# A change to a kernel

A Trainium2 kernel in raw Bass. Each change is traced through the code before it is run; then its result is given, and at the end why.

## The inputs

From the reference program:

~~~python
kernel_name = 'mk_conv_preact_d1_conv_nchw64_r2_933e22'
~~~

The reference program's inputs, by name, type and shape:

~~~text
x: float32 [4, 32, 128, 128]
L0_conv_qw: float32 [32, 32, 3, 3]
L0_conv_qb: float32 [32]
L0_conv_kw: float32 [32, 32, 3, 3]
L0_conv_kb: float32 [32]
L0_conv_vw: float32 [32, 32, 3, 3]
L0_conv_vb: float32 [32]
L0_conv_gq: float32 [128]
L0_conv_bq: float32 [128]
L0_conv_gk: float32 [128]
L0_conv_bk: float32 [128]
L0_conv_gv: float32 [128]
L0_conv_bv: float32 [128]
L0_conv_bias_table: float32 [225, 8]
L0_conv_proj_w: float32 [128, 128]
L0_conv_proj_b: float32 [128]
L0_conv_c1w: float32 [32, 32, 3, 3]
L0_conv_c1b: float32 [32]
L0_conv_c2w: float32 [32, 32, 3, 3]
L0_conv_c2b: float32 [32]
~~~

## The kernel

This version passes the check below. Parts that the changes do not touch are left out, as marked.

~~~python
from contextlib import ExitStack
import numpy as np
import concourse.bass as bass
from concourse import mybir
F32 = mybir.dt.float32
F16 = mybir.dt.float16
BF16 = mybir.dt.bfloat16
ALU = mybir.AluOpType
ACT = mybir.ActivationFunctionType
AX = mybir.AxisListType
P = 128
B, C, IMG = 4, 32, 128
WIN = 16
TS = WIN // 2
TOK = TS * TS
E = 4 * C
HEADS = 8
HD = E // HEADS
HP = HEADS // 2
NROW = IMG // WIN
NWIN = IMG // WIN
PAIRS = NROW * NWIN // 2
G = IMG // 2
NT = G * G
HROWS = WIN + 2
HALF = TS + 1
NPAIR = NWIN // 2
QKV = 3 * E
VW = 2 * HD + 1
GN_EPS = 1e-5
LN_EPS = 1e-5
# ... lines 32 to 47 stand in the diff
        def psum(name, shape, dt=F32):
            return ctx.enter_context(nc.psum_tensor(name, shape, dt))
        def sem(name):
            return ctx.enter_context(nc.semaphore(name))
        y_ps = [psum(f"y_ps{i}", [P, 512]) for i in range(2)]
        t_ps = psum("t_ps", [P, 2, 2, P])
        s_ps = psum("s_ps", [P, 2, 512])
        pt_ps = psum("pt_ps", [P, HP, P])
        o_bank = psum("o_bank", [P, 512])
        o_ps = o_bank[:, 0:HP * 2 * VW].rearrange("p (h w d) -> p h w d", h=HP, w=2)
        ox_ps = psum("ox_ps", [P, 512])
# ... lines 59 to 72 stand in the diff
        w1s = sb("w1s", [P, 4, P])
        w2s = sb("w2s", [P, 4, P])
        w1_hi = sb("w1_hi", [P, 4, P], F16)
        w1_lo = sb("w1_lo", [P, 4, P], F16)
        w2_hi = sb("w2_hi", [P, 4, P], F16)
        w2_lo = sb("w2_lo", [P, 4, P], F16)
        A_VEC, A_PROJ, A_C1, A_C2 = 3, 11, 12, 13
        amax = sb("amax", [P, 14])
        amax_all = sb("amax_all", [P, 14])
# ... lines 82 to 93 left out
        sw = sb("sw", [P, 3])
# ... lines 95 to 106 left out
        xr = sb("xr", [P, G, G])
# ... lines 108 to 110 left out
        h_hi = sb("h_hi", [P, G + 1, G + 1], F16)
        h_lo = sb("h_lo", [P, G + 1, G + 1], F16)
        xf = [sb(f"xf{i}", [P, 512]) for i in range(T2N)]
        xs = [sb(f"xs{i}", [P, NPAIR, 2, HALF * 2 * TS]) for i in range(2)]
        xnf = [sb(f"xnf{i}", [P, NPAIR, 2, HALF * 2 * TS]) for i in range(2)]
        x_hi = [sb(f"x_hi{i}", [P, NPAIR, 2, HALF * 2 * TS], F16) for i in range(2)]
        x_lo = [sb(f"x_lo{i}", [P, NPAIR, 2, HALF * 2 * TS], F16) for i in range(2)]
        ot = [sb(f"ot{i}", [P, 512]) for i in range(2)]
# ... lines 119 to 134 left out
        loaded_qkv = sem("loaded_qkv")
        loaded_consts = sem("loaded_consts")
        zeroed = sem("zeroed")
        amax_done = sem("amax_done")
        w_scaled = sem("w_scaled")
        w_hi_done = sem("w_hi_done")
# ... lines 141 to 146 stand in the diff
        h_split = sem("h_split")
        xr_hi_done = sem("xr_hi_done")
        xr_split = sem("xr_split")
        xf_biased = sem("xf_biased")
        xr_summed = sem("xr_summed")
        setup_dve = sem("setup_dve")
# ... lines 153 to 164 left out
        xr_begun = sem("xr_begun")
# ... lines 166 to 168 left out
        xhi_done = sem("xhi_done")
# ... lines 170 to 179 left out
        qkt_done = sem("qkt_done")
        scores_done = sem("scores_done")
        biased = sem("biased")
# ... lines 183 to 186 left out
        pt_copied = sem("pt_copied")
# ... lines 188 to 191 left out
        ot_copied = sem("ot_copied")
        proj_done = sem("proj_done")
        xr_added = sem("xr_added")
# ... lines 195 to 202 left out
        y_ready = sem("y_ready")
        stored = sem("stored")
# ... lines 205 to 207 left out
        def head(b, step, last=None):
            for i in HEAD:
                step(i, b * PAIRS, b * (PAIRS // 2), b * NROW, b * (NROW // 2), 0, b, last=last)
        def steps(e, b, step, followed):
            for i in range(HEAD.stop, PAIRS + 5):
                step(i, b * PAIRS, b * (PAIRS // 2), b * NROW, b * (NROW // 2), 0, b, followed)
        def rows_of(t, z):
            return t[:, :, z, 2 * TS * (1 - z):2 * TS * (TS + 1 - z)]
# ... lines 216 to 222 left out
        proj_bank = [[s_ps[:, w, 256:512] for w in range(2)] for r in range(6)]
        proj_bank += [[ox_ps[:, 0:256], t_bank[:, 0:256]], [ox_ps[:, 0:256], pt_bank[:, 0:256]]]
# ... lines 225 to 234 left out
            for b in range(B):
                image(b, b < B - 1)
        def has(n):
            return 0 <= n < PAIRS
        block = ctx.enter_context(nc.Block())
        @block.sync
# ... lines 241 to 248 stand in the diff
                    cols = slice(NT // 4 * k, NT // 4 * (k + 1))
                    sp.dma_start(xst[:, cols], x_al[b, :, cols]).then_inc(loaded_xst[k], 16)
            def row(b, r):
                if r >= 2:
                    sp.wait_ge(xn_done, b * NROW + r)
                else:
# ... lines 255 to 281 stand in the diff
        def _(v):
            n = [0]
            def link(ins):
                n[0] += 1
                ins.then_inc(setup_dve, 1)
                v.wait_ge(setup_dve, n[0])
            v.memset(neg_half[:, :], -0.5).then_inc(xr_begun, 1)
            v.memset(wait_slot[:, :], 0.0).then_inc(xn_done, 1)
            v.memset(q_aff[:, :, :], 0.0)
            v.memset(xn_aff[:, :], 0.0).then_inc(xr_added, ADD0)
            v.memset(pbias[:, :], 0.0).then_inc(y_ready, 1)
            v.memset(up[:, :], 0.0).then_inc(stored, 16)
# ... lines 294 to 297 left out
            def spread(n, lo, hi):
                v.wait_ge(spread_pe, 2 * n + 1)
                v.tensor_reduce(top[0:hi - lo, :], t_ps[0:hi - lo, 0, 0, :], AX.X, ALU.max).then_inc(topped, 1)
                v.wait_ge(topped, n + 1)
                v.tensor_scalar(top_diag[0:hi - lo, 0:hi - lo], idf[0:hi - lo, 0:hi - lo], top[0:hi - lo, 0:1], None,
# ... lines 303 to 317 stand in the diff
            link(v.tensor_scalar(cw[:, :], sw[:, :], XN_UP, None, ALU.mult))
            for t in range(3):
                cols = slice(E * t, E * (t + 1))
                v.tensor_scalar(bst[:, cols], bst[:, cols], cw[:, t:t + 1], None, ALU.mult).then_inc(bias_scaled, 1)
            link(v.tensor_tensor(eps_y[:, :], cw[:, :], cw[:, :], ALU.mult))
            def low_weights():
                for t in range(3):
                    cols = slice(E * t, E * (t + 1))
                    v.wait_ge(w_hi_done, t + 1)
                    v.scalar_tensor_tensor(w_lo[:, :, cols], wst[:, :, cols], sw[:, t:t + 1], w_hi[:, :, cols],
                                           ALU.mult, ALU.subtract).then_inc(weights_ready, 1)
            def qk_scales():
                for par in range(2):
                    v.tensor_scalar(q_aff[:, par, :], vec[:, GQ:BQ + 1], vec[:, EVEN + par:EVEN + par + 1], SCALE,
                                    ALU.mult, ALU.mult)
                    v.tensor_scalar(k_aff[:, par, :], vec[:, GK:BK + 1], vec[:, EVEN2 + par:EVEN2 + par + 1], None,
                                    ALU.mult)
                link(v.tensor_scalar(eps_y[:, :], eps_y[:, :], LN_EPS, None, ALU.mult))
            def largest():
                v.wait_ge(loaded_consts, 16 * 4)
                v.tensor_reduce(amax[:, A_PROJ:A_PROJ + 1], projw[:, :, :], AX.XY, ALU.max, apply_absolute_value=True)
                v.tensor_reduce(amax[:, A_C1:A_C1 + 1], w1s[:, :, :], AX.XY, ALU.max, apply_absolute_value=True)
                v.tensor_reduce(amax[:, A_C2:A_C2 + 1], w2s[:, :, :], AX.XY, ALU.max, apply_absolute_value=True).then_inc(
                    amax_done, 1)
            def conv_scales():
                spread(1, A_PROJ, A_C2 + 1)
                a_vec = lambda k: amax_all[:, A_VEC + k:A_VEC + k + 1]
                v.tensor_scalar(wtop[:, :], amax_all[:, A_C1:A_C2 + 1], 1e-15, None, ALU.max)
                link(v.scalar_tensor_tensor(vb[:, 0:1], a_vec(GV), LN_BOUND, a_vec(BV), ALU.mult, ALU.add))
# ... lines 347 to 362 left out
                v.tensor_scalar(pbias[:, :], pt_ps[:, 0, 0:1], vec[:, PB:PB + 1], up[:, 0:1], ALU.add, ALU.mult).then_inc(
                    c_scales, 1)
                v.wait_ge(c_scales, 1)
            def low_conv_weights():
                for j, (w, hi, lo) in enumerate(((w1s, w1_hi, w1_lo), (w2s, w2_hi, w2_lo))):
                    v.wait_ge(c_hi_done, j + 1)
                    v.scalar_tensor_tensor(lo[:, :, :], w[:, :, :], w_up[:, j:j + 1], hi[:, :, :], ALU.mult,
                                           ALU.subtract).then_inc(c_scaled, 1)
# ... lines 371 to 376 left out
            def moments(b):
                v.wait_ge(gn_chain, b * 7 + 1)
                v.tensor_copy(wait_slot[:, :], vec[:, 0:1])
                v.bn_aggr(gmv[:, :], gst[:, :, :]).then_inc(gn_dve, 1)
            def mean_scale(b):
# ... lines 382 to 384 left out
                v.tensor_tensor(gm[:, 1:2], gmv[:, 0:1], gm[:, 0:1], ALU.subtract).then_inc(gn_chain, 1)
                v.wait_ge(gn_chain, b * 7 + 3)
                v.scalar_tensor_tensor(gm[:, 2:3], gm[:, 1:2], gm[:, 1:2], gmv[:, 1:2], ALU.mult, ALU.add).then_inc(
                    gn_dve, 1)
            def variance(b):
                v.wait_ge(gn_pe, b * 2 + 2)
                v.tensor_scalar(gm[:, 3:4], t_ps[:, 0, 0, 0:1], GN_EPS, None, ALU.add).then_inc(gn_dve, 1)
            def row_scales(b):
                v.wait_ge(gn_pool, b + 1)
                v.tensor_scalar(xn_aff[:, 0:1], gm[:, 4:5], XN_UP, None, ALU.mult).then_inc(gn_chain, 1)
                v.wait_ge(gn_chain, b * 7 + 4)
                v.scalar_tensor_tensor(xn_aff[:, 1:2], gm[:, 0:1], -1.0, xn_aff[:, 0:1], ALU.mult, ALU.mult).then_inc(
                    xn_scales, 1)
            def start_scales(b):
                v.tensor_tensor(gm[:, 7:8], gm[:, 4:5], up[:, 0:1], ALU.mult).then_inc(gn_chain, 1)
                v.wait_ge(gn_chain, b * 7 + 5)
                v.tensor_tensor(gm[:, 5:6], gm[:, 0:1], gm[:, 7:8], ALU.mult).then_inc(gn_chain, 1)
                v.wait_ge(gn_chain, b * 7 + 6)
                v.tensor_tensor(gm[:, 6:7], pbias[:, :], gm[:, 5:6], ALU.subtract).then_inc(gn_chain, 1)
                v.wait_ge(gn_chain, b * 7 + 7)
            def row(r, r0):
                v.wait_ge(xn_raw, r0 + (r + 1))
                t = xnf[r % 2][:, :, :, :].rearrange("p m z (n t) -> p (m z n) t", t=2 * TS)
                v.memset(t[0:C, :, 0:2], 0.0)
                v.memset(t[3 * C:4 * C, :, 2 * TS - 2:2 * TS], 0.0).then_inc(xn_done, 1)
            def low(b, t):
                rows = slice(T1R * t, T1R * (t + 1))
                v.wait_ge(gelu_done, b * T1N + (t + 1))
                v.tensor_scalar(h_hi[:, rows, :], hst[t % 6][:, :, :], up[:, 1:2], None, ALU.mult).then_inc(
                    h_hi_done, 1)
                v.wait_ge(h_hi_done, b * T1N + (t + 1))
                v.scalar_tensor_tensor(h_lo[:, rows, :], hst[t % 6][:, :, :], up[:, 1:2], h_hi[:, rows, :],
                                       ALU.mult, ALU.subtract).then_inc(h_split, 1)
            def border(b, done, zeros):
                v.wait_ge(h_split, b * T1N + done)
                for h in (h_hi, h_lo):
                    if done == T1N:
                        rows, edge = slice(T1R * BORDER1, G + 1), h[0:64, G:G + 1, :]
                    else:
                        rows, edge = slice(0, T1R * BORDER1), h[64:128, 0:1, :]
                    ins = v.memset(edge, 0.0)
                ins.then_inc(h_rows, 1)
                v.wait_ge(h_rows, b * 2 + zeros)
                for h in (h_hi, h_lo):
                    for q in range(4):
                        out_of = 0 if q % 2 else G
                        ins = v.memset(h[32 * q:32 * q + 32, rows, out_of:out_of + 1], 0.0)
                ins.then_inc(h_border, 1)
            def step(i, p0, h0, r0, rr0, row0, b=None, followed=False, last=None):
                if followed and i == PAIRS - 2:
                    mean_scale(b + 1)
                if followed and i == PAIRS - 1:
                    variance(b + 1)
                if followed and i == PAIRS + 1:
                    for r in range(2):
                        row(r, (b + 1) * NROW)
                if has(i + 5):
# ... lines 442 to 449 left out
                    v.tensor_copy(wait_slot[:, :], vec[:, 0:1])
# ... lines 451 to 453 left out
                if last is not None and i == HEAD.start:
                    for t in range(BORDER1, T1N):
                        low(last, t)
                    border(last, T1N, 2)
                if last is not None:
                    for t in result_in.get(i, ()):
                        sum_input(last, t)
                        result(last, t)
                if has(i):
                    v.wait_ge(scores_done, p0 + (i + 1))
                    if i >= 4:
                        v.wait_ge(ptr_done, p0 + (i - 3))
                    v.tensor_tensor(sc[i % 4][:, :, :, :].rearrange("p (a h) k w -> p a (h k w)", a=2),
                                    s_ps[:, :, 0:256], biasS[:, :, :], ALU.add).then_inc(biased, 1)
                if has(i):
                    v.wait_ge(biased, p0 + (i + 1))
                    if i >= 2:
# ... lines 471 to 476 stand in the diff
                    if m >= 2:
                        v.wait_ge(pv_done, p0 + (m - 1))
                    v.tensor_copy(pt[m % 2][:, :, :], pt_ps[:, :, :]).then_inc(pt_copied, 1)
                if i % 4 == 1 and 2 <= (i + 11) // 4 < NROW:
                    row((i + 11) // 4, r0)
                if has(i - 3):
# ... lines 483 to 488 left out
                    for par in range(2):
                        q = slice(64 * par, 64 * par + 64)
                        ins = v.tensor_tensor(
                            on[m % 4][q, :, :, :],
                            o_ps[q, :, :, HD * par:HD * (par + 1)].rearrange("p h w d -> p w h d"),
                            rs[m % 2][q, :, :].rearrange("p h w -> p w h").unsqueeze(3).to_broadcast(
# ... lines 495 to 514 stand in the diff
                    if i == PAIRS - 4:
                        moments(b + 1)
                for t in low_in.get(i, ()):
                    low(b, t)
                if followed and i == PAIRS - 1:
                    row_scales(b + 1)
                    start_scales(b + 1)
            def sum_input(b, t):
                v.wait_ge(xf_biased, b * T2N + (t + 1))
                v.scalar_tensor_tensor(xf[t][:, :], xr[:, T2R * t:T2R * (t + 1), :].rearrange("p i j -> p (i j)"),
                                       x_down[:, 0:1], xf[t][:, :], ALU.mult, ALU.add).then_inc(xr_summed, 1)
            def result(b, t):
                v.wait_ge(c2_done, b * T2N + (t + 1))
                v.wait_ge(xr_summed, b * T2N + (t + 1))
                v.scalar_tensor_tensor(xf[t][:, :], c2_bank[t], y_down[:, 1:2], xf[t][:, :], ALU.mult,
                                       ALU.add).then_inc(y_ready, 1)
            def image(b, followed):
                steps(v, b, step, followed)
                low(b, 9)
                border(b, BORDER1, 1)
                if followed:
                    head(b + 1, step, b)
                else:
# ... lines 538 to 540 left out
                    for t in range(T2N):
# ... lines 542 to 551 left out
            row(0, 0)
            row(1, 0)
# ... lines 554 to 560 left out
        def _(pool):
            for t in v_bd:
                pool.memset(t[:, :, :, :], 0.0)
            for t in x_hi + x_lo:
                pool.memset(t[:, :, 0, 0:2 * TS], 0.0)
                pool.memset(t[:, :, 1, 2 * TS * TS:2 * TS * HALF], 0.0)
            for t in (xr_hi, xr_lo):
                for k in (0, G + 1):
                    pool.memset(t[:, k:k + 1, :], 0.0)
# ... lines 570 to 576 stand in the diff
            pool.wait_ge(zeroed, 2)
            pool.wait_ge(bias_scaled, 3)
            n = [0]
            def bias_link(ins):
# ... lines 581 to 590 stand in the diff
            def low(r, z, p0, r0, first=False):
                pool.wait_ge(xhi_done, (r0 + r) * 2 + z + 1)
                if r >= 2 or not first:
                    pool.wait_ge(conv_done, p0 + (4 * r - 4))
                pool.tensor_tensor(rows_of(x_lo[r % 2], z), rows_of(xnf[r % 2], z), rows_of(x_hi[r % 2], z),
                                   ALU.subtract).then_inc(xlo_done, 1)
            def split(b, r):
                pool.wait_ge(xr_hi_done, b * NROW + (r + 1))
                rows = slice(TS * r + 1, TS * (r + 1) + 1)
                pool.tensor_tensor(xr_lo[:, rows, 1:G + 1], xr[:, TS * r:TS * (r + 1), :], xr_hi[:, rows, 1:G + 1],
                                   ALU.subtract).then_inc(xr_split, 1)
            def step(i, p0, h0, r0, rr0, row0, b=None, followed=False, last=None):
                if has(i + 5):
# ... lines 604 to 608 left out
                    pool.tensor_tensor(ln_ve[j][:, :], ln_mv[j][:, :, 1], eps_y[:, :], ALU.add)
                    pool.tensor_scalar(ln_nm[j][:, :], ln_mv[j][:, :, 0], -1.0, None, ALU.mult).then_inc(
# ... lines 611 to 615 left out
                    pool.tensor_tensor(ln_nr[j][:, :], ln_nm[j][:, :], ln_rs[j][:, :], ALU.mult).then_inc(
                        ln_scales, 1)
                    pool.tensor_tensor(ln_vs[j][:, 0, :], vec[:, WIN0:WIN1 + 1],
                                       ln_rs[j][:, 2:3].to_broadcast([P, 2]), ALU.mult)
                    pool.wait_ge(ln_scales, p0 + (m + 1))
                    pool.tensor_tensor(ln_vs[j][:, 1, :], vec[:, WIN0:WIN1 + 1],
                                       ln_nr[j][:, 2:3].to_broadcast([P, 2]), ALU.mult).then_inc(ln_v_scales, 1)
                if has(i):
                    pool.wait_ge(maxed, p0 + (i + 1))
                    pool.tensor_tensor(sc[i % 4][:, :, :, :], sc[i % 4][:, :, :, :],
                                       mx[i % 2][:, :, :].unsqueeze(2).to_broadcast([P, HP, TOK, 2]),
                                       ALU.subtract).then_inc(shifted, 1)
# ... lines 628 to 649 left out
        def _(act):
            act.wait_ge(w_scaled, 1)
            for t in range(3):
                cols = slice(E * t, E * (t + 1))
                act.activation(w_hi[:, :, cols], wst[:, :, cols], ACT.Identity, scale=sw[:, t:t + 1]).then_inc(
                    w_hi_done, 1)
            act.wait_ge(zeroed, 2)
            def row(r, r0, rr0, first=False):
                act.wait_ge(loaded_xs[r % 2], (rr0 + (r // 2 + 1)) * 16)
                if not first:
                    act.wait_ge(xlo_done, (r0 + (r - 1)) * 2)
                act.activation(xnf[r % 2][:, :, :, :], xs[r % 2][:, :, :, :], ACT.Identity, scale=xn_aff[:, 0:1],
                               bias=xn_aff[:, 1:2]).then_inc(xn_raw, 1)
            def high(r, z, p0, r0, first=False):
                act.wait_ge(xn_done, r0 + (r + 1) + 1)
                if r >= 2 or not first:
                    act.wait_ge(conv_done, p0 + (4 * r - 4))
                act.activation(rows_of(x_hi[r % 2], z), rows_of(xnf[r % 2], z), ACT.Copy).then_inc(xhi_done, 1)
            def gelu(b, t, src, **scaled):
                act.activation(hst[t % 6][:, :, :], src, ACT.Gelu, **scaled).then_inc(gelu_done, 1)
# ... lines 670 to 676 left out
            def split(b, r):
                act.wait_ge(xr_added, b * NROW + (r + 1) + ADD0)
                act.activation(xr_hi[:, TS * r + 1:TS * (r + 1) + 1, 1:G + 1], xr[:, TS * r:TS * (r + 1), :],
                               ACT.Copy).then_inc(xr_hi_done, 1)
            def start_xr(k):
                act.activation(xr[:, G // 4 * k:G // 4 * (k + 1), :].rearrange("p i j -> p (i j)"),
                               xst[:, NT // 4 * k:NT // 4 * (k + 1)],
                               ACT.Identity, scale=gm[:, 7:8], bias=gm[:, 6:7]).then_inc(xr_begun, 1)
            def step(i, p0, h0, r0, rr0, row0, b=None, followed=False, last=None):
                if i % 4 == 0 and i >= 8:
                    r = (i - 8) // 4
                    act.wait_ge(ot_done, p0 + (4 * r + 4))
                    if r >= 2:
                        act.wait_ge(proj_done, r0 + (r - 1))
                    act.activation(ot[r % 2][:, :], ox_ps[:, :], ACT.Copy).then_inc(ot_copied, 1)
# ... lines 692 to 695 left out
                if i % 2 == 0 and has(i + 2):
# ... lines 697 to 707 left out
                    ins.then_inc(qkt_done, 1)
# ... lines 709 to 733 left out
                for t in c1_in.get(i, ()):
                    if t < RAW1:
                        act.wait_ge(c1_done, b * T1N + (t + 1))
                        act.activation(hst[t][:, :, :], c1_tile(t), ACT.Identity, scale=y_down[:, 0:1],
                                       bias=vec[:, C1B:C1B + 1]).then_inc(h_raw, 1)
# ... lines 739 to 757 left out
                if i in start_in:
                    if last is not None:
                        act.wait_ge(xr_split, last * NROW + NROW)
                        act.wait_ge(xr_summed, last * T2N + 2 * (start_in[i] + 1))
                    act.wait_ge(gn_chain, b * 7 + 7)
                    start_xr(start_in[i])
            def biased_input(b, t):
                if t == 0:
                    act.wait_ge(xf_loaded, b * (T2N * 16) + T2N * 16)
                act.activation(xf[t][:, :], xf[t][:, :], ACT.Identity, bias=vec[:, C2B:C2B + 1]).then_inc(xf_biased, 1)
            def image(b, followed):
# ... lines 769 to 771 left out
                act.activation(wait_exp[:, :], vec[:, 0:1], ACT.Exp)
# ... lines 773 to 780 left out
            act.activation(wait_exp[:, :], vec[:, 0:1], ACT.Exp)
# ... lines 782 to 787 left out
        def _(pe):
            def spread(n, lo, hi):
                pe.wait_ge(amax_done, 2 * n + 1)
                pe.transpose(t_ps[0:hi - lo, 0, 0, :], amax[:, lo:hi], idf[:, :]).then_inc(spread_pe, 1)
# ... lines 792 to 800 left out
            def mean_of_phases(b, n, of):
                pe.wait_ge(gn_dve, b * 3 + n)
                pe.matmul(t_ps[:, 0, 0, 0:1], selm[:, :], of, start=True, stop=True).then_inc(gn_pe, 1)
            def c1(b, t):
                if t == 0:
                    pe.wait_ge(c_scaled, 2)
                pe.wait_ge(xr_split, b * NROW + min((T1R * (t + 1) - 1) // TS, NROW - 1) + 1)
                if t < 2:
                    pe.wait_ge(ln_v, b * PAIRS + PAIRS - 1 + t)
                elif t < RAW1:
                    pe.wait_ge(h_raw, b * RAW1 + (t - 1))
                elif t < 6:
                    pe.wait_ge(biased, b * PAIRS + PAIRS)
                elif t < 8:
                    pe.wait_ge(h_raw, b * RAW1 + (t - 3))
                elif t == 10:
                    if b < B - 1:
                        pe.wait_ge(gn_dve, (b + 1) * 3 + 3)
                    else:
                        pe.wait_ge(qkt_done, (b + 1) * (PAIRS // 2))
                else:
                    pe.wait_ge(gelu_done, b * T1N + (t - 3))
                for a in range(4):
                    ay, ax = a // 2, a % 2
                    for n, (ww, xx) in enumerate(((w1_hi, xr_hi), (w1_hi, xr_lo), (w1_lo, xr_hi))):
                        ins = pe.matmul(c1_bank[t][:, 0:T1R * (G + 1)], ww[:, a, :],
                                        xx[:, T1R * t + ay:T1R * (t + 1) + ay, ax:ax + G + 1],
                                        start=(a == 0 and n == 0), stop=(a == 3 and n == 2))
                ins.then_inc(c1_done, 1)
            def by_feature(m, p0, r0, last=None):
                if has(m):
                    pe.wait_ge(normed, p0 + (m + 1))
                    if m == PAIRS - 4:
                        pe.wait_ge(xr_added, r0 + m // 4 + ADD0)
                    elif m % 4 == 0 and m >= 4:
                        pe.wait_ge(ot_copied, r0 + m // 4)
                    pe.transpose(ox_ps[:, P * (m % 4):P * (m % 4 + 1)], on[m % 4][:, :, :, :].rearrange(
                        "p w h d -> p (w h d)"), idf[:, :]).then_inc(ot_done, 1)
            def step(i, p0, h0, r0, rr0, row0, b=None, followed=False, last=None):
                if has(i + 5):
                    m = i + 5
                    r, s = m // 4, m % 4
                    if s == 0:
                        pe.wait_ge(xlo_done, (r0 + (r + 1)) * 2)
                    if m >= 2:
                        pe.wait_ge(ln_v, p0 + (m - 1))
# ... lines 847 to 860 stand in the diff
                        c1(last, 11)
                        c1(last, 12)
                    for t in c2_in.get(i, ()):
                        c2(last, t)
                if i < PAIRS + 4:
                    for t in c1_in.get(i, ()):
                        c1(b, t)
                if has(i + 3):
                    m = i + 3
                    pe.wait_ge(ln_qk, p0 + (m + 1))
                    if m % 2 == 0 and m >= 2:
                        pe.wait_ge(qkt_done, h0 + m // 2)
                    if m == 0 and last is not None:
                        pe.wait_ge(gelu_done, last * T1N + 11)
# ... lines 875 to 880 stand in the diff
                    if i == 0 and last is not None:
                        pe.wait_ge(y_ready, last * T2N + 2 + 1)
                    if i >= 1:
                        pe.wait_ge(biased, p0 + i)
                    if i % 4 == 1 and 9 <= i < 32:
                        pe.wait_ge(xr_added, r0 + (i - 9) // 4 + 1 + ADD0)
                    for w in range(2):
                        for half in range(2):
                            rows = slice(64 * half, 64 * half + 64)
                            out = s_ps[:, half, 0:256].rearrange("p (h k w) -> p h k w", h=2, w=2)
                            ins = pe.matmul(out[:, :, :, w],
                                            q_m[h % 2][rows, i % 2, w, :, :].rearrange("p a t -> p (a t)"),
                                            k_m[h % 2][rows, i % 2, w, :, :], start=True, stop=True)
                    ins.then_inc(scores_done, 1)
                if has(i - 2):
                    m = i - 2
                    pe.wait_ge(exped, p0 + (m + 1))
                    if m == 0 and last is not None:
                        pe.wait_ge(y_ready, last * T2N + 6 + 1)
                    if m >= 1:
                        pe.wait_ge(pt_copied, p0 + m)
                    for g in range(HP):
                        ins = pe.transpose(pt_ps[:, g, :], sc[m % 4][:, g, :, :].rearrange("p k w -> p (k w)"),
                                           idf[:, :])
                    ins.then_inc(ptr_done, 1)
                if has(i - 3):
                    m = i - 3
                    pe.wait_ge(pt_copied, p0 + (m + 1))
                    if m == 0 and last is not None:
                        pe.wait_ge(y_ready, last * T2N + 7 + 1)
                    if m >= 1:
                        pe.wait_ge(normed, p0 + m)
                    for g in range(HP):
                        ins = pe.matmul(o_ps[:, g, :, :].rearrange("p w d -> p (w d)"), pt[m % 2][:, g, :],
# ... lines 915 to 945 stand in the diff
                    mean_of_phases(b + 1, 1, gmv[:, 0:1])
                if followed and i == PAIRS - 2:
                    mean_of_phases(b + 1, 2, gm[:, 2:3])
            def c2(b, t):
                if t == 0:
# ... lines 951 to 955 left out
                elif t == 2:
                    pe.wait_ge(xr_added, b * NROW + NROW + ADD0)
                elif t == 3:
                    pe.wait_ge(normed, b * PAIRS + PAIRS)
                elif t == 4:
                    pe.wait_ge(xr_added, b * NROW + NROW + ADD0)
                else:
                    pe.wait_ge(y_ready, b * T2N + (t - 2) + 1)
                for a in range(4):
                    ay, ax = a // 2, a % 2
                    for n, (ww, hh) in enumerate(((w2_hi, h_hi), (w2_hi, h_lo), (w2_lo, h_hi))):
                        ins = pe.matmul(c2_bank[t], ww[:, a, :],
# ... lines 968 to 970 left out
            def image(b, followed):
                steps(pe, b, step, followed)
                if followed:
                    head(b + 1, step, b)
                else:
                    c1(b, 11)
# ... lines 977 to 990 stand in the diff
            images(image)
def _phases(n):
    p = np.arange(P)
    return p // (2 * C), p // C % 2, p % C
def _group_weights(w, e_out, shift):
    py, px, ci = _phases(P)
    oy, ox, co = e_out
    wp = np.zeros((P, 4, len(co)), w.dtype)
    for a in range(4):
# ... lines 1000 to 1002 left out
        k, m = np.nonzero(ok)
        wp[k, a, m] = w[co[m], ci[k], ky[k, m], kx[k, m]]
    return wp
def _row_weights(w, e_out):
    col, ci = np.divmod(np.arange(P), C)
    oy, ox, co = e_out
    wp = np.zeros((P, 4, len(co)), w.dtype)
    for a in range(4):
        ky = a - oy[None, :] + 0 * ci[:, None]
        kx = col[:, None] - ox[None, :]
        k, m = np.nonzero((ky >= 0) & (ky < 3) & (kx >= 0) & (kx < 3))
# ... lines 1014 to 1023 left out
    conv_attention(nc, out=out, **args)
# ... lines 1025 to 1027 left out
def _lay_out(inputs):
# ... lines 1029 to 1031 left out
    x_al = np.ascontiguousarray(xp).reshape(B, P, NT)
    win = np.zeros((B, C, NROW, NWIN, HROWS, HROWS), x.dtype)
    win[..., 1:-1, 1:-1] = x.reshape(B, C, NROW, WIN, NWIN, WIN).transpose(0, 1, 2, 4, 3, 5)
    x_sh = np.stack([win[..., c:c + 2 * TS:2] for c in range(4)], axis=1)
    x_sh = x_sh.reshape(B, 4, C, NROW, NPAIR, 2, HALF, 2, TS).transpose(0, 1, 2, 3, 4, 7, 6, 8, 5)
    x_sh = np.ascontiguousarray(x_sh).reshape(B, P, NROW, NWIN * HROWS * TS)
    e = np.arange(E)
    order = list(range(HP))
    hd, py, c4, px = np.unravel_index(e, (HEADS, 2, HD // 4, 2))
    f_nat = (hd * (HD // 4) + c4) * 4 + py * 2 + px
    py, hd, c4, px = np.unravel_index(e, (2, HEADS, HD // 4, 2))
    e_qk = (py, px, hd * (HD // 4) + c4)
    hd_v = 2 * np.array(order)[hd // 2] + hd % 2
    e_v = (py, px, hd_v * (HD // 4) + c4)
    r_v = np.concatenate([f_nat[HD * (2 * hp + par):HD * (2 * hp + par + 1)] for par in range(2) for hp in order])
    e_ph = _phases(P)
    e_m = e_ph[2] * 4 + e_ph[0] * 2 + e_ph[1]
    wqkv = np.concatenate([_row_weights(g["qw"], e_qk), _row_weights(g["kw"], e_qk), _row_weights(g["vw"], e_v)],
                          axis=2)
    bqkv = np.concatenate([g["qb"][e_qk[2]], g["kb"][e_qk[2]], g["vb"][e_v[2]]])
    bqkv = np.ascontiguousarray(np.broadcast_to(bqkv, (P, QKV)))
    w1 = _group_weights(g["c1w"], e_ph, (1, 1, -1))
    w2 = _group_weights(g["c2w"], e_ph, (-1, -1, 1))
    pos = np.stack(np.meshgrid(np.arange(TS), np.arange(TS), indexing="ij")).reshape(2, -1)
    rel = pos[:, :, None] - pos[:, None, :] + TS - 1
    full = g["bias_table"][rel[0] * (2 * TS - 1) + rel[1]]
    bias_t = np.stack([full[:, :, [2 * hp + par for hp in order]] for par in range(2)])
    bias_t = bias_t.transpose(0, 1, 3, 2)[..., None]
    bias_t = np.broadcast_to(bias_t, (2, TOK, HP, TOK, 2))
    bias_t = np.ascontiguousarray(bias_t).reshape(P, 2, HP * TOK)
    proj_t = g["proj_w"][e_m][:, r_v].T.reshape(2, 64, P)
    proj_t = np.ascontiguousarray(np.concatenate([proj_t, proj_t], axis=1).transpose(1, 0, 2))
    by_par = [np.tile(g[n][r_v].reshape(2, 64), 2) for n in ("gv", "bv")]
    even = (e // HD % 2 == 0).astype(np.float32)
    even2 = (e // (2 * HD) % 2 == 0).astype(np.float32)
# ... lines 1067 to 1077 stand in the diff
~~~

## The check

Each version is built for the chip and then run in the instruction-level simulator with its race detector on. The run must end, and the outputs must be finite and agree with the reference within bounds. A version can fail by a data race, a semaphore race, a deadlock, NaN or inf, wrong values, a read of memory that it has not written, or a refusal by the build. The simulator fills memory that was never written with NaN and refuses most reads of bytes that still belong to an earlier tile.

## Change 1, to the kernel above

~~~diff
--- before.py
+++ after.py
@@ -32,16 +32,18 @@
 SCALE = (C // HEADS) ** -0.5
 XN_UP = 64.0
 W_TOP = 16.0
+B_STEPS = (4096.0, 1.0, 1.0 / 1024)
+B_REL = 2.0 ** -16
 F16_TOP = 60000.0
 LN_BOUND = float(E) ** 0.5
 GN_BOUND = float(IMG)
-GQ, BQ, GK, BK, GV, BV, PB, C1B, EVEN, ODD, C2B, EVEN2, ODD2, WIN0, WIN1, GVP, GVP1, BVP, BVP1 = range(19)
-NVEC = 19
+GQ, BQ, GK, BK, GV, BV, PB, C1B, EVEN, ODD, C2B, EVEN2, ODD2, WIN0, WIN1, GVP, GVP1, BVP, BVP1, BROW = range(20)
+NVEC = 20
 T1R = 5
 T1N = (G + 1) // T1R
 T2R = 8
 T2N = G // T2R
-def conv_attention(nc, x_al, x_sh, wqkv, bqkv, bias_t, proj_t, vecs, w1, w2, ident, sel_mean, sel_ones, out):
+def conv_attention(nc, x_al, x_sh, wqkv, bqkv, bias_t, proj_t, vecs, w1, w2, ident, sel_mean, out):
     with ExitStack() as ctx:
         def sb(name, shape, dt=F32):
             return ctx.enter_context(nc.sbuf_tensor(name, shape, dt))
@@ -59,14 +61,15 @@
         vec = sb("vec", [P, NVEC])
         idf = sb("idf", [P, P])
         selm = sb("selm", [P, P])
-        ones_f = sb("ones_f", [P, P])
-        ones_b = sb("ones_b", [P, P], BF16)
         wst = sb("wst", [P, 4, QKV])
         w_hi = sb("w_hi", [P, 4, QKV], F16)
         w_lo = sb("w_lo", [P, 4, QKV], F16)
         bst = sb("bst", [P, QKV])
-        b_parts = sb("b_parts", [P, QKV], BF16)
-        b_tmp = sb("b_tmp", [P, QKV], BF16)
+        b_part = [sb(f"b_part{j}", [P, QKV], F16) for j in range(3)]
+        b_tmp = sb("b_tmp", [P, QKV])
+        b_max = sb("b_max", [P, 3])
+        w_b = sb("w_b", [P, 2, QKV // 2], F16)
+        x_u = [sb(f"x_u{i}", [P, 2, NPAIR, P], F16) for i in range(2)]
         biasS = sb("biasS", [P, 2, HP * TOK])
         projw = sb("projw", [P, 2, P])
         projg = sb("projg", [P, 2, P])
@@ -141,6 +144,8 @@
         c_scales = sem("c_scales")
         bias_scaled = sem("bias_scaled")
         bias_split = sem("bias_split")
+        b_maxed = sem("b_maxed")
+        loaded_u = [sem(f"loaded_u{i}") for i in range(2)]
         c_scaled = sem("c_scaled")
         c_hi_done = sem("c_hi_done")
         h_hi_done = sem("h_hi_done")
@@ -241,8 +246,7 @@
         def _(sp):
             def load(dst, src, done):
                 sp.dma_start(dst[tuple(slice(None) for _ in dst.shape)], src).then_inc(done, 16)
-            for dst, src in ((wst, wqkv), (vec, vecs), (idf, ident), (bst, bqkv), (ones_f, sel_ones),
-                             (selm, sel_mean)):
+            for dst, src in ((wst, wqkv), (vec, vecs), (idf, ident), (bst, bqkv), (selm, sel_mean)):
                 load(dst, src, loaded_qkv)
             def load_image(b):
                 for k in range(4):
@@ -255,27 +259,50 @@
                     sp.wait_ge(xn_done, b * NROW + 1)
                 sp.dma_start(xs[r % 2][:, :, :, :], x_sh[b, :, r, :].rearrange("p (m z t) -> p m z t", m=NPAIR, z=2)).then_inc(
                     loaded_xs[r % 2], 16)
+            def with_bias_rows(b, r):
+                sp.wait_ge(xhi_done, (b * NROW + r) * 2 + 2)
+                for x in range(2):
+                    rows = slice(32 * x, 32 * x + 96)
+                    sp.dma_start(x_u[r % 2][rows, x, :, :], x_hi[r % 2][rows, :, 1, 0:2 * TS * TS]).then_inc(
+                        loaded_u[r % 2], 16)
+            def store(b, t):
+                sp.wait_ge(y_ready, b * T2N + (t + 1) + 1)
+                sp.dma_start(out[b, :, 512 * t:512 * (t + 1)], xf[t][:, :]).then_inc(stored, 16)
             def image(b, followed):
-                for r in range(4, NROW):
-                    row(b, r)
+                for r in range(3, 6):
+                    row(b, r + 2)
+                    with_bias_rows(b, r)
                 sp.wait_ge(stored, b * (T2N * 16) + 16)
                 for t in range(T2N):
                     sp.dma_start(xf[t][:, :], x_al[b, :, 512 * t:512 * (t + 1)]).then_inc(xf_loaded, 16)
                 if followed:
                     sp.wait_ge(xr_begun, b * 4 + 5)
                     load_image(b + 1)
-                    for r in range(4):
+                with_bias_rows(b, 6)
+                with_bias_rows(b, 7)
+                if followed:
+                    for r in range(2):
                         row(b + 1, r)
-                for t in range(T2N):
-                    sp.wait_ge(y_ready, b * T2N + (t + 1) + 1)
-                    sp.dma_start(out[b, :, 512 * t:512 * (t + 1)], xf[t][:, :]).then_inc(stored, 16)
+                    for r in range(2):
+                        with_bias_rows(b + 1, r)
+                        row(b + 1, r + 2)
+                for t in range(5):
+                    store(b, t)
+                if followed:
+                    row(b + 1, 4)
+                    with_bias_rows(b + 1, 2)
+                for t in range(5, T2N):
+                    store(b, t)
             load_image(0)
             for r in range(2):
                 row(0, r)
             for dst, src in ((projw, proj_t), (w1s, w1), (w2s, w2), (biasS, bias_t)):
                 load(dst, src, loaded_consts)
-            for r in range(2, 4):
-                row(0, r)
+            for r in range(2):
+                with_bias_rows(0, r)
+                row(0, r + 2)
+            row(0, 4)
+            with_bias_rows(0, 2)
             images(image)
             sp.wait_ge(stored, 16 * B * T2N + 16)
         @block.vector
@@ -303,15 +330,18 @@
                                 ALU.mult).then_inc(amax_done, 1)
                 v.wait_ge(spread_pe, 2 * n + 2)
                 link(v.tensor_copy(amax_all[:, lo:hi], t_ps[:, 0, 0, 0:hi - lo]))
-            v.wait_ge(loaded_qkv, 16 * 6)
+            v.wait_ge(loaded_qkv, 16 * 5)
             for t in range(3):
                 v.tensor_reduce(amax[:, t:t + 1], wst[:, :, E * t:E * (t + 1)], AX.XY, ALU.max,
                                 apply_absolute_value=True)
             v.tensor_reduce(amax[:, A_VEC:A_PROJ], vec[:, 0:C1B + 1].unsqueeze(2), AX.X, ALU.max,
                             apply_absolute_value=True).then_inc(amax_done, 1)
-            v.tensor_copy(ones_b[:, :], ones_f[:, :])
+            v.tensor_reduce(b_max[:, :], bst[:, :].rearrange("p (t e) -> p t e", t=3), AX.X, ALU.max,
+                            apply_absolute_value=True).then_inc(b_maxed, 1)
             spread(0, 0, A_PROJ)
-            link(v.tensor_scalar(sw[:, :], amax_all[:, 0:3], 1e-15, None, ALU.max))
+            v.wait_ge(b_maxed, 1)
+            link(v.scalar_tensor_tensor(sw[:, :], b_max[:, :], B_REL, amax_all[:, 0:3], ALU.mult, ALU.max))
+            link(v.tensor_scalar(sw[:, :], sw[:, :], 1e-15, None, ALU.max))
             link(v.reciprocal(cw[:, :], sw[:, :]))
             v.tensor_scalar(sw[:, :], cw[:, :], W_TOP, None, ALU.mult).then_inc(w_scaled, 1)
             v.wait_ge(w_scaled, 1)
@@ -471,6 +501,20 @@
                         v.wait_ge(shifted, p0 + (i - 1))
                     v.tensor_reduce(mx[i % 2][:, :, :], sc[i % 4][:, :, :, :].rearrange("p h k w -> p h w k"), AX.X,
                                     ALU.max).then_inc(maxed, 1)
+                if i % 4 == 0 and i >= 8:
+                    r = (i - 8) // 4
+                    v.wait_ge(proj_done, r0 + (r + 1))
+                    if i == 8:
+                        v.wait_ge(xr_begun, b * 4 + 5)
+                    rows = xr[:, TS * r:TS * (r + 1), :].rearrange("p i (m w j) -> p w (i m) j", w=2, j=TS)
+                    if r < 6:
+                        v.tensor_tensor(rows, rows, s_ps[:, :, 256:512].rearrange("p w (n j) -> p w n j", j=TS),
+                                        ALU.add).then_inc(xr_added, 1)
+                    else:
+                        for w in range(2):
+                            ins = v.tensor_tensor(rows[:, w, :, :], rows[:, w, :, :],
+                                                  proj_bank[r][w].rearrange("p (n j) -> p n j", j=TS), ALU.add)
+                        ins.then_inc(xr_added, 1)
                 if has(i - 2):
                     m = i - 2
                     v.wait_ge(ptr_done, p0 + (m + 1))
@@ -495,20 +539,6 @@
                                 [64, 2, HP, HD]),
                             ALU.mult)
                     ins.then_inc(normed, 1)
-                if i % 4 == 0 and i >= 8:
-                    r = (i - 8) // 4
-                    v.wait_ge(proj_done, r0 + (r + 1))
-                    if i == 8:
-                        v.wait_ge(xr_begun, b * 4 + 5)
-                    rows = xr[:, TS * r:TS * (r + 1), :].rearrange("p i (m w j) -> p w (i m) j", w=2, j=TS)
-                    if r < 6:
-                        v.tensor_tensor(rows, rows, s_ps[:, :, 256:512].rearrange("p w (n j) -> p w n j", j=TS),
-                                        ALU.add).then_inc(xr_added, 1)
-                    else:
-                        for w in range(2):
-                            ins = v.tensor_tensor(rows[:, w, :, :], rows[:, w, :, :],
-                                                  proj_bank[r][w].rearrange("p (n j) -> p n j", j=TS), ALU.add)
-                        ins.then_inc(xr_added, 1)
                 if followed:
                     for j in stats_in.get(i, ()):
                         stats(b + 1, j)
@@ -570,7 +600,7 @@
                     ins = pool.memset(t[:, 1:G + 1, k:k + 1], 0.0)
             ins.then_inc(zeroed, 1)
             pool.wait_ge(zeroed, 1)
-            pool.wait_ge(loaded_qkv, 16 * 6)
+            pool.wait_ge(loaded_qkv, 16 * 5)
             for t in v_bd:
                 ins = pool.tensor_copy(t[:, :, :, VW - 1], vec[:, WIN0:WIN1 + 1].unsqueeze(1).to_broadcast([P, HP, 2]))
             ins.then_inc(zeroed, 1)
@@ -581,10 +611,24 @@
                 n[0] += 1
                 ins.then_inc(bias_split, 1)
                 pool.wait_ge(bias_split, n[0])
-            for j in range(3):
-                bias_link(pool.tensor_copy(b_tmp[:, :], bst[:, :]))
-                bias_link(pool.tensor_copy(b_parts[32 * j:32 * j + 32, :], b_tmp[32 * j:32 * j + 32, :]))
-                bias_link(pool.tensor_tensor(bst[:, :], bst[:, :], b_tmp[:, :], ALU.subtract))
+            bias_link(pool.tensor_scalar(b_part[0][:, :], bst[:, :], 1.0 / B_STEPS[0], None, ALU.mult))
+            bias_link(pool.tensor_scalar(b_tmp[:, :], b_part[0][:, :], B_STEPS[0], None, ALU.mult))
+            bias_link(pool.tensor_tensor(bst[:, :], bst[:, :], b_tmp[:, :], ALU.subtract))
+            bias_link(pool.tensor_copy(b_part[1][:, :], bst[:, :]))
+            bias_link(pool.tensor_tensor(bst[:, :], bst[:, :], b_part[1][:, :], ALU.subtract))
+            bias_link(pool.tensor_scalar(b_part[2][:, :], bst[:, :], 1.0 / B_STEPS[2], None, ALU.mult))
+            pool.wait_ge(w_hi_done, 3)
+            by_phase = lambda t: t.rearrange("p (n x) -> p x n", x=2)
+            bias_link(pool.tensor_copy(w_b[:, :, :], by_phase(w_hi[:, 1, :])))
+            for j in (2, 1, 0):
+                for x in range(2):
+                    rows = slice(96 * (1 - x), 96 * (1 - x) + j + 1)
+                    bias_link(pool.tensor_copy(w_b[rows, x, :], by_phase(b_part[j][:, :])[rows, x, :]))
+            for t in x_u:
+                for x in range(2):
+                    rows = slice(96 * (1 - x), 96 * (1 - x) + 32)
+                    bias_link(pool.tensor_copy(t[rows, x, :, :].rearrange("p m t -> p (m t)"),
+                                               vec[rows, BROW:BROW + 1].to_broadcast([32, NPAIR * P])))
             def inverse(b):
                 pool.wait_ge(gn_dve, b * 3 + 3)
                 pool.tensor_tensor(gm[:, 4:5], gm[:, 3:4], neg_half[:, 0:1], ALU.pow).then_inc(gn_pool, 1)
@@ -847,14 +891,19 @@
                     elif last is not None:
                         pe.wait_ge(gelu_done, last * T1N + (7, 12)[m])
                     y = y_ps[m % 2][:, 0:QKV]
-                    pe.matmul(y, ones_b[0:96, :], b_parts[0:96, :], start=True, stop=False)
-                    for a in range(4):
+                    for a in (2, 0, 3, 1):
                         cols = {0: slice(0, E // 2), 3: slice(E // 2, E)}.get(a, slice(0, E))
-                        for xx, ww in ((x_hi, w_hi), (x_hi, w_lo), (x_lo, w_hi)):
-                            ins = pe.matmul(y.rearrange("p (t e) -> p t e", t=3)[:, :, cols],
-                                            xx[r % 2][:, s, a % 2, 2 * TS * (a // 2):2 * TS * (a // 2 + TS)],
-                                            ww[:, a, :].rearrange("p (t e) -> p t e", t=3)[:, :, cols],
-                                            start=False, stop=(a == 3 and xx is x_lo))
+                        for xx, ww in ((x_hi, w_hi), (x_hi, w_lo), (x_lo, w_hi))[a == 1:]:
+                            pe.matmul(y.rearrange("p (t e) -> p t e", t=3)[:, :, cols],
+                                      xx[r % 2][:, s, a % 2, 2 * TS * (a // 2):2 * TS * (a // 2 + TS)],
+                                      ww[:, a, :].rearrange("p (t e) -> p t e", t=3)[:, :, cols],
+                                      start=(a == 2 and ww is w_hi and xx is x_hi), stop=False)
+                    if s == 0:
+                        pe.wait_ge(loaded_u[r % 2], 32 * (rr0 + r // 2 + 1))
+                    for x in range(2):
+                        ins = pe.matmul(y.rearrange("p (n x) -> p x n", x=2)[:, x, :],
+                                        x_u[r % 2][:, x, s, :], w_b[:, x, :],
+                                        start=False, stop=x == 1)
                     ins.then_inc(conv_done, 1)
                 if last is not None:
                     if i == HEAD.start:
@@ -875,6 +924,23 @@
                     for t in range(2):
                         ins = pe.transpose(t_ps[:, t, m % 2, :], qk_n[m % 2][:, t, :], idf[:, :])
                     ins.then_inc(tr_done, 1)
+                if i % 4 == 0 and i >= 8:
+                    r = (i - 8) // 4
+                    pe.wait_ge(ot_copied, r0 + (r + 1))
+                    if r < 6:
+                        pe.wait_ge(biased, p0 + i)
+                    if r == 6:
+                        pe.wait_ge(qkt_done, h0 + PAIRS // 2)
+                    if r == 7:
+                        pe.wait_ge(pt_copied, p0 + PAIRS)
+                    for par in range(2):
+                        for w in range(2):
+                            half = slice(64 * w, 64 * w + 64)
+                            ins = pe.matmul(proj_bank[r][w].rearrange("p (i m j) -> p i m j", i=TS, m=NPAIR),
+                                            projg[half, par, :],
+                                            ot[r % 2][half, :].rearrange("p (m a i j) -> p a i m j", m=NPAIR, a=2, i=TS)[
+                                                :, par, :, :, :], start=par == 0, stop=par == 1)
+                    ins.then_inc(proj_done, 1)
                 if has(i):
                     h = i // 2
                     pe.wait_ge(qkt_done, h0 + (h + 1))
@@ -915,31 +981,14 @@
                                         v_bd[m % 8][:, g, :, :].rearrange("p w d -> p (w d)"),
                                         start=True, stop=True)
                     ins.then_inc(pv_done, 1)
-                if i % 4 == 0 and i >= 8:
-                    r = (i - 8) // 4
-                    pe.wait_ge(ot_copied, r0 + (r + 1))
-                    if r < 6:
-                        pe.wait_ge(biased, p0 + (i + 1))
-                    if r == 6:
-                        pe.wait_ge(qkt_done, h0 + PAIRS // 2)
-                    if r == 7:
-                        pe.wait_ge(pt_copied, p0 + PAIRS)
-                    for par in range(2):
-                        for w in range(2):
-                            half = slice(64 * w, 64 * w + 64)
-                            ins = pe.matmul(proj_bank[r][w].rearrange("p (i m j) -> p i m j", i=TS, m=NPAIR),
-                                            projg[half, par, :],
-                                            ot[r % 2][half, :].rearrange("p (m a i j) -> p a i m j", m=NPAIR, a=2, i=TS)[
-                                                :, par, :, :, :], start=par == 0, stop=par == 1)
-                    ins.then_inc(proj_done, 1)
                 if i == PAIRS + 4:
                     for t in c1_in[i]:
                         c1(b, t)
                 if i == 4 and b > 0:
                     pe.wait_ge(y_ready, (b - 1) * T2N + T2N + 1)
-                if i == PAIRS + 1:
+                if i % 4 == 1:
                     by_feature(i - 5, p0, r0)
-                if i != PAIRS:
+                if i % 4 > 0:
                     by_feature(i - 4, p0, r0)
                 if followed and i == PAIRS - 3:
                     pe.wait_ge(qkt_done, h0 + PAIRS // 2)
@@ -977,14 +1026,14 @@
                     c1(b, 12)
                     for t in range(T2N):
                         c2(b, t)
-            pe.wait_ge(loaded_qkv, 16 * 6)
+            pe.wait_ge(loaded_qkv, 16 * 5)
             spread(0, 0, A_PROJ)
             mean_of_phases(0, 1, gmv[:, 0:1])
             mean_of_phases(0, 2, gm[:, 2:3])
             mean_of_proj()
             spread(1, A_PROJ, A_C2 + 1)
             pe.wait_ge(weights_ready, 3)
-            pe.wait_ge(bias_split, 9)
+            pe.wait_ge(bias_split, 17)
             pe.wait_ge(zeroed, 2)
             head(0, step)
             pe.wait_ge(c_scales, 1)
@@ -1067,11 +1116,9 @@
     first = (np.arange(P) % 2 == 0).astype(np.float32)
     vecs = np.stack([g["gq"][f_nat], g["bq"][f_nat], g["gk"][f_nat], g["bk"][f_nat], g["gv"][r_v], g["bv"][r_v],
                      g["proj_b"][e_m], g["c1b"][e_ph[2]], even, 1 - even, g["c2b"][e_ph[2]], even2, 1 - even2, first, 1 - first,
-                     *by_par[0], *by_par[1]], axis=1)
+                     *by_par[0], *by_par[1], np.tile([*B_STEPS] + [0.0] * (C - 3), 4).astype(np.float32)], axis=1)
     ident = np.eye(P, dtype=np.float32)
     sel_mean = (e[:, None] % C == e[None, :] % C).astype(np.float32) / 4
-    sel_ones = np.zeros((P, P), np.float32)
-    sel_ones[[0, 32, 64]] = 1.0
     arrays = dict(x_al=x_al, x_sh=x_sh, wqkv=wqkv, bqkv=bqkv, bias_t=bias_t, proj_t=proj_t, vecs=vecs,
-                  w1=w1, w2=w2, ident=ident, sel_mean=sel_mean, sel_ones=sel_ones)
+                  w1=w1, w2=w2, ident=ident, sel_mean=sel_mean)
     return {k: np.ascontiguousarray(v) for k, v in arrays.items()}, None
~~~

### Trace

1. Hunks in order.
 - Constants: B_STEPS, B_REL, a 20th `vec` column BROW; `sel_ones` dropped.
 - SBUF: `ones_f`, `ones_b`, `b_parts` out; `b_part[3]`, fp32 `b_tmp`, `b_max`, `w_b`, `x_u[2]` in.
 - Semaphores `b_maxed`, `loaded_u[2]`.
 - SP: five setup loads; `with_bias_rows` DMAs from `x_hi` into `x_u`; rows and stores reordered.
 - DVE setup: `b_max` folded into `sw`. DVE step: the `xr_added` block moves ahead of `pt_copied` and `normed`.
 - Pool: bias split into three fp16 parts, `w_b` and the constant rows of `x_u` filled.
 - PE: conv order (2,0,3,1) plus two `x_u` matmuls; proj moved ahead of scores, its wait `biased` i+1 becomes i; `by_feature` rescheduled; `bias_split` 17.
 - Host: BROW data.

2. Setup counts. The SP tuple holds wst, vec, idf, bst, selm: five loads, and all three waits say 16 * 5. `bias_split`: 6 part links, 1 `w_b` copy, 3*2 row copies, 2*2 fills = 17, as PE waits. `w_hi` is read after `w_hi_done` 3, and ACT reaches that after `w_scaled` and before its `zeroed` wait, so no cycle.

3. Do the bias rows meet the right weights? For a phase x, `_row_weights` gives kx = col - x. For x=0 column group 3 (rows 96..127) has zero weight; for x=1 group 0 (rows 0..31). The DMA writes `slice(32 * x, 32 * x + 96)`: rows 0..95 for x=0, 32..127 for x=1. Pool fills 96..127 and 0..31, so the writers are disjoint and together cover all rows. The j loop runs 2,1,0 with j+1 rows, leaving part 0,1,2 in rows 96,97,98 (or 0,1,2). BROW repeats (4096, 1, 1/1024, zeros) every 32 rows, which matches. px is the last digit of both e_qk and e_v, so `(n x)` splits the phases.

4. Is fp16 range kept? `sw` is at least b_max * 2^-16, so the scaled bias is at most 2^16 * 16 * 64 = 2^26. Part 0 is at most 2^14; its residual is about 2^14; the next residual is about 8, and times 1024 gives 8192. All fit. `link` orders both new `sw` operations, and `b_maxed` orders the reduce.

5. Conv group. The start flag falls on a=2 with x_hi and w_hi, whose columns are the full E of each t. All 384 columns therefore have their bit set before a=0, a=3, a=1 add. For a=1, `[a == 1:]` drops x_hi*w_hi, which the `x_u` pair supplies from `x_hi[..., 1, 0:128]`, the same window as a=1 reads. Even columns end with stop=False; the Trainium skill's PSUM page says last_mm has no observable effect on hardware, and the x=1 matmul that follows in the same bank has stop=True. Both operands are fp16 with K=128, output stride 2.

6. `x_u` ordering. Each row has two DMAs of 16 on `loaded_u[r % 2]`; PE at s=0 waits 32 * (rr0 + r//2 + 1): rows 0, 2, 6 of image 0 give 32, 64, 128. The DMA for r waits `xhi_done` (b*NROW+r)*2+2. ACT's high(r) waited `conv_done` p0+4r-4, which is the end of row r-2, the last reader of `x_u[r % 2]`. That also closes the next overwrite of `x_hi`: conv of row r cannot complete before its `loaded_u`. The two increments that share the semaphore are waited at their full sum, as the DMA page requires.

7. Can the SP queue block? In setup, row(0,2) sits behind `with_bias_rows(0,0)`. ACT's row(2) itself needs `xlo_done` of row 0, hence high(0); no cycle. At an image change, stores 0..4 precede row(b+1,4) and the DMAs for row 2. Store 4 needs y_ready 6 of that image. PE at i=2 already waits y_ready 7, and conv of row 2 comes at i=3, so the wait closes without it. Stores 5..7 need up to y_ready 9, waited by PE at i=4; row 3 is convolved at i=7. For rows 3..5, row r+2 waits DVE row(r), and high(r) waits for conv of row r-2. `load_image(b + 1)` now also waits for high(5), after conv m=15 at PE i=10. The keys of `stats_in` are left out, so a stats step placed very early cannot be checked.

8. Proj at i=8, r=0: PE waits ot_copied 1 and biased 8, so scores(7) have been read from the shared s_ps banks. It writes columns 256:512, then scores(8) start, which clears bits but not data; the proj group is finished by then. DVE reads the columns after biased(8), which waited `scores_done` 9, so PE is not writing. PE scores(9) wait xr_added 1 + ADD0. Middle: i=20, r=3, scores(21) wait xr_added 4 + ADD0. Last: i=28, r=5, scores(29) wait xr_added 6 + ADD0. Closed by `if i % 4 == 1 and 9 <= i < 32`.

9. `by_feature`: i=5 gives m=0,1; i=6 gives 2; i=7 gives 3; i=33 gives 28,29; i=35 gives 31. None is missed. m=4 at i=9 waits ot_copied 1, already needed by the proj of i=8. m=28 waits xr_added 7 + ADD0, from DVE step 32, which depends on PE step 32 only. No cycle.

10. r=6 at i=32 writes `ox_ps` and `t_bank`. Its waits are ot_copied 7 and qkt_done 16. In a followed image, DVE `variance(b + 1)` reads t_ps at the start of step 31. Is that read ordered before the write? Formerly the proj stood behind the pv of m=29, which waits pt_copied 30, a DVE step 31 increment after variance. Now it stands in front of that pv. PE step 31 waits only for DVE step 30: biased 31, pt_copied 29, normed 28.

11. Other routes to that order: `ot_copied` 7 is issued in ACT step 32, after all of ACT step 31. If exp(31) is in ACT step 31, its shifted 32 comes from maxed 32, a DVE step 31 increment after variance, and the order holds. Likewise a c1 tile with `biased` b*PAIRS+PAIRS at PE i=32 precedes the proj and orders it. The exp block and `c1_in` are left out, so the printed lines neither prove a race nor close it.

12. r=7 at i=36 waits pt_copied 32 (DVE step 33), which frees pt_bank, and ot_copied 8, which frees ox_ps. DVE's early `xr_begun` wait at i=8 depends on ACT `start_xr`, which needs xr_split, xr_summed and gn_chain, none from DVE step 8. `on[0]` of m=0 is transposed at PE i=5 and overwritten by normed(4) at DVE i=7; the reuse wait of DVE is left out, but nothing in the delay forms a cycle.

13. Growth in bytes per partition: 2304 removed; 2304 + 1536 + 12 + 768 + 4096 + 4 = 8720 added, net 6416. The full total cannot be formed.

14. Weighing: the arithmetic, counts and buffers of the new bias path close. The riskiest new access is the proj write of t_bank at i=32 against the variance read; a hidden ACT or c1 wait plausibly orders it. The s_ps reuse, the other new hazard, closes on DVE's `scores_done` wait ahead of the read and the xr_added wait of scores at i%4 == 1. The forecast is a pass, with a data race on t_bank as the main alternative.

Verdict before the run: it passes the check (chance of passing: 67 in 100).

### Result

The version passed the check. It also gave the right result on a Trainium2 chip.

## Why change 1 passed

A near version failed with a data race:

~~~text
PsumBankConflict: PSUM bank conflict (core 0): DVE READ(s_ps) and the earlier PE WRITE(s_ps) both use PSUM bank 3, partitions 0-31, and nothing orders them: the earlier instruction is PE instruction #301 and engine DVE is only synchronized with PE instructions through #298.
Prior Instruction I-9044 :  PE Matmult out=[dt.float32@s_ps_set+1:[[1024, 128], [2, 128]]] in=[dt.float32@k_m0_set+128:[[512, 64], [1, 128]], dt.float32@q_m0_set+128:[[512, 64], [1, 128]]] start_tensor_calc=True stop_tensor_calc=True tile_size=(64, 128) tile_position=(0, 0) 
[cut]
~~~

From that version to this one:

~~~diff
--- before.py
+++ after.py
@@ -490,4 +490,16 @@
                         sum_input(last, t)
                         result(last, t)
+                if has(i):
+                    v.wait_ge(scores_done, p0 + (i + 1))
+                    if i >= 4:
+                        v.wait_ge(ptr_done, p0 + (i - 3))
+                    v.tensor_tensor(sc[i % 4][:, :, :, :].rearrange("p (a h) k w -> p a (h k w)", a=2),
+                                    s_ps[:, :, 0:256], biasS[:, :, :], ALU.add).then_inc(biased, 1)
+                if has(i):
+                    v.wait_ge(biased, p0 + (i + 1))
+                    if i >= 2:
+                        v.wait_ge(shifted, p0 + (i - 1))
+                    v.tensor_reduce(mx[i % 2][:, :, :], sc[i % 4][:, :, :, :].rearrange("p h k w -> p h w k"), AX.X,
+                                    ALU.max).then_inc(maxed, 1)
                 if i % 4 == 0 and i >= 8:
                     r = (i - 8) // 4
@@ -504,16 +516,4 @@
                                                   proj_bank[r][w].rearrange("p (n j) -> p n j", j=TS), ALU.add)
                         ins.then_inc(xr_added, 1)
-                if has(i):
-                    v.wait_ge(scores_done, p0 + (i + 1))
-                    if i >= 4:
-                        v.wait_ge(ptr_done, p0 + (i - 3))
-                    v.tensor_tensor(sc[i % 4][:, :, :, :].rearrange("p (a h) k w -> p a (h k w)", a=2),
-                                    s_ps[:, :, 0:256], biasS[:, :, :], ALU.add).then_inc(biased, 1)
-                if has(i):
-                    v.wait_ge(biased, p0 + (i + 1))
-                    if i >= 2:
-                        v.wait_ge(shifted, p0 + (i - 1))
-                    v.tensor_reduce(mx[i % 2][:, :, :], sc[i % 4][:, :, :, :].rearrange("p h k w -> p h w k"), AX.X,
-                                    ALU.max).then_inc(maxed, 1)
                 if has(i - 2):
                     m = i - 2
~~~

The likeliest break was the moved DVE add that reads `s_ps[:, :, 256:512]`. PE now issues the projection before scores(i) in each step with i % 4 == 0 from i=8 to i=28 (r < 6), and both use the two `s_ps` banks. `proj_done` therefore says nothing about the scores matmuls that follow.

In the passing order, DVE first executes `v.wait_ge(scores_done, p0 + (i + 1))`, so scores(i) has finished before the projection columns are read. Scores(i+1) is held by PE's `xr_added` wait under `if i % 4 == 1 and 9 <= i < 32`. Before the change, the projection followed scores(i), so `proj_done` covered it.

The near version put the `xr_added` block ahead of the `scores_done` wait. Its message shows DVE synchronized through PE #298 while #301, a write of `s_ps` from `q_m0` and `k_m0`, was unordered. That likely means #298 is the projection's last matmul and #301 the third scores matmul (w=1, half=0). The DVE read is likely the `xr_added` add; the message does not name the instruction.

The rule is in the PSUM page: two engines may not access one bank and quadrant at once, even at disjoint columns. The near version on a chip: not run.

The trace in hindsight. Step 8 decided it: it named the `scores_done` 9 wait ahead of the read and the `xr_added` wait of scores(9), exactly the two sides of the hazard. Step 14 nevertheless ranked the `t_bank` write as riskier.

Step 4 is false at "the next residual is about 8, and times 1024 gives 8192": below 2^14 fp16 spacing is at most 8, so the residual is at most 4 and the product at most 4096. The range conclusion stands.

Steps 10 and 11 rested on left-out lines (the exp block, `c1_in`, `t_bank`); step 7 on `stats_in`, and step 12 on the `on` reuse wait. The simulator pass reports no race in any of them; which line orders `t_bank` is not printed.

To carry over. When a matmul group moves ahead of another group in the same PSUM bank and quadrant, check that the reader of the first group also waits for the second, or that the second group waits for that reader, since disjoint columns of one bank and quadrant still conflict.
